# A change to a kernel

A Trainium2 kernel in raw Bass. Each change is traced through the code before it is run; then its result is given, and at the end why.

## The inputs

From the reference program:

~~~python
kernel_name = 'mk_gnn_resnorm_d2_gnn_r8_e57a64'
~~~

The reference program's inputs, by name, type and shape:

~~~text
x: float32 [12500, 64]
src: int32 [400000]
dst: int32 [400000]
L0_gnn_W1: float32 [128, 64]
L0_gnn_b1: float32 [64]
L0_gnn_W2: float32 [64, 64]
L0_gnn_b2: float32 [64]
L1_gnn_W: float32 [64, 256]
L1_gnn_att_src: float32 [1, 4, 64]
L1_gnn_att_dst: float32 [1, 4, 64]
L1_gnn_bias: float32 [64]
~~~

## The kernel

This version passes the check below. Parts that the changes do not touch are left out, as marked.

~~~python
import concourse.bass as bass
from concourse import mybir
from contextlib import ExitStack
N, E, D, H = 12500, 400000, 64, 4
P = 128
NB = -(-N // P)
LAST = N - (NB - 1) * P
TG = 8
GE = TG * P
GS = 8
TS = TG * GS
NT = E // P
NG = -(-E // GE)
NS = -(-NG // GS)
G = NS * GS
T = G * TG
EP = T * P
XW = D + 1 + H
UW = H * (D + 1)
YW = UW + H + 1
BIG = 2.0 ** 100
STEPS = G + NB - 1
AHEAD = 2 * GS - 1
PAST = AHEAD + 1
BF = 3 * D
PADNODE = 1000000
NC = -(-NT // P)
RL = NT - (NC - 1) * P
# ... lines 29 to 35 stand in the diff
    f32, i32, bf16 = mybir.dt.float32, mybir.dt.int32, mybir.dt.bfloat16
    ALU, ACT, AX = mybir.AluOpType, mybir.ActivationFunctionType, mybir.AxisListType
    ds = bass.ds
    ctx = ExitStack()
    with ctx:
        def sb(name, shape, dt=f32):
            return ctx.enter_context(nc.sbuf_tensor(name, shape, dt))
        def sem(name):
            return ctx.enter_context(nc.semaphore(name))
        state = sb("state", [P, NB * UW])
        big = sb("big", [P, 2 * TS * XW + NB * XW])
        x1 = big[:, 2 * TS * XW:].rearrange("p (b d) -> p b d", d=XW)
        S = sb("S", [P, 4 * TG, P], bf16)
        ST = sb("ST", [P, TG, P], bf16)
        Y = sb("Y", [P, TG, YW])
        rowD = sb("rowD", [32, GE], i32)
        rowX = sb("rowX", [P, GE + 1])
        rowR = rowX[0:32, :]
        rowA = sb("rowA", [P, GE])
# ... lines 55 to 60 left out
        ident = sb("ident", [P, P])
        identb = sb("identb", [P, P], bf16)
        iotaf = rowX[:, 0:P]
# ... lines 64 to 66 left out
        adst = sb("adst", [P, NB, H])
        adp = sb("adp", [P, NB, 3, H], bf16)
        Mx = sb("Mx", [P, NB, H])
# ... lines 70 to 75 left out
        warm = sb("warm", [P, 2])
        dd = sb("dd", [P, 2, H])
# ... lines 78 to 97 stand in the diff
        b2r = Yf[0:1, 0:2 * TG * D].rearrange("p (a c) -> p a c", a=2)
        b2p = Yf[0:1, 2 * TG * D:2 * TG * D + 3 * TG * D // 2].bitcast(bf16).rearrange("p (k c) -> p k c", k=3)
        pu = ctx.enter_context(nc.psum_tensor("pu", [P, 2 * 512], f32))
        ps = [ctx.enter_context(nc.psum_tensor(f"ps{i}", [P, 512], f32)) for i in range(6)]
        ps += [pu[:, 0:512], pu[:, 512:1024]]
# ... lines 103 to 109 stand in the diff
        g1 = big[:, 0:2 * TS * XW].rearrange("p (t d) -> p t d", d=XW)
        h1 = Yf[:, 0:TG * D].rearrange("p (t d) -> p t d", d=D)
        az1 = Yf[:, TG * D:2 * TG * D].rearrange("p (t d) -> p t d", d=D)
        az2 = Yf[:, 2 * TG * D:3 * TG * D]
        h2 = Yf[:, 3 * TG * D:4 * TG * D]
        h2p = rowX[:, 0:3 * TG * D // 2].bitcast(bf16).rearrange("p (k c) -> p k c", k=3)
        h1T = rowA[:, 0:4 * P].rearrange("p (t e) -> p t e", e=P)
        Sf = S[:, 2 * TG:4 * TG, :].rearrange("p t n -> p (t n)").bitcast(f32).rearrange("p (t n) -> p t n", n=P)
        rows_i = big[:, 0:NC * P].bitcast(i32)
# ... lines 119 to 126 stand in the diff
        dst_in = [sem("dst_in0"), sem("dst_in1")]
        gath = [[sem(f"gath{l}{p}") for p in range(2)] for l in range(2)]
        row_in = sem("row_in")
        fredge_flatd = sem("fredge_flatd")
        gdone = sem("gdone")
        LAGS = [{"rel": 0, "S": 0, "stp0": 0, "stp1": 0, "sts0": 0, "sts1": 0, "z0": 0, "z1": 0, "az0": 0,
# ... lines 133 to 137 left out
        L = [{n: sem(f"l{l}_{n}") for n in LAGS[l]} for l in range(2)]
# ... lines 139 to 164 left out
        def prime(eng, l, names):
            for n in names.split():
                eng.sem_inc(L[l][n], PAST - LAGS[l][n])
        spl = sem("split")
# ... lines 169 to 179 stand in the diff
        block = ctx.enter_context(nc.Block())
        def supers(eng, body):
            with eng.Fori(0, NS // 2) as q:
# ... lines 183 to 186 left out
        def apart(eng):
            eng.sem_inc(idle, 1)
        def steps(eng, l, i, first, turn):
            apart(eng)
            with eng.Fori(0, GS) as r:
                g = i * GS + r
                b0 = eng.snap(first, min_val=0, max_val=NB - 1)
                b1 = eng.value_load(Bt[0:1, ds(g + (AHEAD + 1), 1)], min_val=0, max_val=NB - 1)
# ... lines 195 to 197 left out
        def first_block(eng, name):
            first = eng.alloc_register(name)
            eng.reg_mov(first, eng.value_load(Bt[0:1, AHEAD:AHEAD + 1], min_val=0, max_val=NB - 1))
            return first
# ... lines 202 to 236 stand in the diff
                    sp.wait_ge(gdone, i + (l * NS + 1))
                    sp.dma_start(idx[:, half, :], srcT_dram[:, ds(i * TS, TS)]).then_inc(idx_in[half], 16)
# ... lines 239 to 246 left out
                if l:
# ... lines 248 to 265 stand in the diff
                           allow_small_or_imprecise_dtypes=True).then_inc(s["cst"], 1)
            nc.gpsimd.iota(blk[:, :], [[P, NB]], base=0, channel_multiplier=0,
                           allow_small_or_imprecise_dtypes=True).then_inc(s["cst"], 1)
            nc.gpsimd.memset(ident[:, :], 0.0).then_inc(s["idn"], 1)
            pool.wait_ge(s["idn"], 1)
            nc.gpsimd.affine_select(out=ident[:, :], in_=ident[:, :], compare_op=ALU.not_equal, fill=1.0,
# ... lines 272 to 282 stand in the diff
                    def steps_before(r):
                        gone = pool.value_load(Bt[0:1, ds(i * GS + r, 1)], min_val=0, max_val=NB - 1)
                        return pool.snap(i * GS + gone + (r + PAST - AHEAD))
                    free = steps_before(0)
                    for r in range(GS):
                        pool.wait_ge(L[l]["y1" if l else "z1"], free)
# ... lines 289 to 299 left out
        def _(dve):
            v = nc.vector
            count = [0]
            def link(ins):
                count[0] += 1
                ins.then_inc(vch, 1)
                dve.wait_ge(vch, count[0])
            link(v.memset(x0[:, NB - 1, :], 0.0))
            link(v.memset(onesb[:, :], 1.0))
# ... lines 309 to 318 stand in the diff
            dve.wait_ge(s["b_ld"], 16)
# ... lines 320 to 371 stand in the diff
                k.after("S", 1)
                v.tensor_scalar(rel[:, :], dstc[:, half, ds(k.r * TG, TG)], blk[:, ds(k.b, 1)], None,
                                ALU.subtract).then_inc(L[k.l]["rel"], 1)
                k.after("rel", 0)
                v.tensor_tensor(S[:, ds(buf, TG), :], iotas[k.l][:, :].unsqueeze(1).to_broadcast([P, TG, P]),
                                rel[:, :].unsqueeze(2).to_broadcast([P, TG, P]),
                                ALU.is_equal).then_inc(L[k.l]["S"], 1)
# ... lines 379 to 418 left out
            dve.sem_inc(fredge_flatd, 2)
# ... lines 420 to 422 left out
            dve.wait_ge(s["b2in"], 16)
            link(v.memset(Y[:, :, :], 0.0))
            dve.sem_inc(clean, 1)
            supers(dve, steps0)
# ... lines 427 to 462 stand in the diff
            link(v.tensor_tensor(adp[:, :, 2, :], Mx[:, :, :], adp[:, :, 1, :], ALU.subtract))
            link(v.tensor_tensor(Mx[:, :, :], x1[:, :, D + 1:XW], adst[:, :, :], ALU.add))
# ... lines 465 to 470 stand in the diff
            link(v.memset(rowR[:, GE:GE + 1], -BIG))
# ... lines 472 to 481 left out
            def maxima(i, q, half):
                def lk(n, ins):
                    ins.then_inc(dvs, 1)
                    dve.wait_ge(dvs, i * 8 + n)
# ... lines 486 to 538 left out
                        v.tensor_tensor(ab, ab, Tm[:, :, :], ALU.add).then_inc(m["acc"], 1)
# ... lines 540 to 595 left out
            def steps1(i, q, half):
# ... lines 597 to 599 left out
                dve.sem_inc(fredge_flatd, 1)
            supers(dve, steps1)
            tails(dve, 1, turn1(0))
            dve.wait_ge(L[1]["acc"], STEPS + PAST)
# ... lines 604 to 650 stand in the diff
                hot = S[:, ds(buf, TG), :]
                for h in range(2):
                    k.after(f"sts{h}", 1)
                    o = ps[h][:, 0:2 * P].bitcast(bf16)
                    for t in range(4):
                        last = t_.transpose(o[:, t * P:t * P + P], hot[:, h * 4 + t, :], identb[:, :])
                    last.then_inc(L[k.l][f"stp{h}"], 1)
            def turn0(half):
                m = L[0]
                def turn(k):
                    if k.has(3):
# ... lines 662 to 665 left out
                        for t in range(TG):
                            last = t_.matmul(ps[6][:, 0:BF].rearrange("p (k d) -> p k d", k=3), hot[:, t, :],
# ... lines 668 to 671 left out
                    if k.has(1):
                        k.after("hts", 2)
                        for h in range(2):
                            k.after(f"h{h}", 1)
                            for j in range(2):
                                last = t_.transpose(ps[2][:, (h * 2 + j) * P:(h * 2 + j) * P + P],
# ... lines 678 to 680 left out
                    if k.has(0):
                        for h in range(2):
                            k.after(f"sts{h}", 0)
                            for j in range(3):
                                t_.matmul(ps[4 + h][:, 0:256], identb[:, :],
                                          g0[:, ds(k.r * TG + (half * TS + 4 * h), 4), j, :], start=(j == 0),
                                          stop=False, skip_group_check=True)
# ... lines 688 to 694 stand in the diff
                        k.after("h2", 2)
                        t_.matmul(ps[7][:, :], onesb[:, :], b2q[:, :], start=True, stop=False,
                                  skip_group_check=True)
                        k.after("hts", 1)
                        for j in range(4):
                            last = t_.matmul(ps[7][:, j * P:j * P + P], h1T[:, j, :], w2d[:, :], start=False,
# ... lines 701 to 704 left out
            def steps0(i, q, half):
                pe.wait_ge(gath[0][half], q * (16 * TS) + 16 * TS)
                pe.sem_inc(gdone, 1)
                steps(pe, 0, i, first0, turn0(half))
            pe.wait_ge(s["b2in"], 16)
            pe.wait_ge(s["idb"], 1)
            prime(pe, 0, "stp0 stp1 htp z0 z1 U z2")
            pe.sem_inc(gdone, 2)
# ... lines 713 to 728 stand in the diff
                apart(pe)
                for j in range(TG):
                    last = t_.transpose(ps[3 + j // 4][0:32, (j % 4) * P:(j % 4) * P + P], edgeA[:, j, :], ident[:, :])
                last.then_inc(sgp, 1)
# ... lines 733 to 737 left out
                for j in range(TG):
                    last = t_.transpose(ps[3][:, 256 + j * GS:256 + j * GS + GS],
# ... lines 740 to 749 left out
            def turn(k):
# ... lines 751 to 763 left out
                if k.has(0):
# ... lines 765 to 767 left out
                    for t in range(TG):
                        last = t_.matmul(ps[2][:, t * 3 * H:(t + 1) * 3 * H], ST[:, t, :], dests,
                                         start=True, stop=True)
                    last.then_inc(L[1]["ad"], 1)
# ... lines 772 to 775 left out
            prime(pe, 1, "stp ad U0 U1")
# ... lines 777 to 805 stand in the diff
                              a[0:(NC - 1) * P * P].rearrange("(c p e) -> p c e", p=P, e=P)
# ... lines 807 to 823 stand in the diff
                    k.after(f"stp{h}", 0)
                    a_.copy(ST[:, h * 4:h * 4 + 4, :],
                            ps[h][:, 0:2 * P].bitcast(bf16).rearrange("p (t n) -> p t n", t=4)
                            ).then_inc(L[k.l][f"sts{h}"], 1)
            def turn0(k):
# ... lines 829 to 847 left out
                if k.has(1):
                    k.after("z2", 1)
                    a_.mul(az2, ps[7][:, :], 0.01).then_inc(m["az2"], 1)
# ... lines 851 to 853 left out
            prime(act, 0, "sts0 sts1 hts az0 az1 az2 hi mid")
# ... lines 855 to 867 stand in the diff
                k.after(f"U{h}", back + 1)
                at = act_tiles.back(back - max(k.tail, 0))
                a_.copy(Y[:, h * 4:h * 4 + 4, UW:YW], edgeE[:, ds(at + h * 4, 4), :])
                a_.copy(Sf[:, h * 4:h * 4 + 4, :], S[:, ds(((k.sn + back) % 2) * TG + 4 * h, 4), :]
                        ).then_inc(L[1][f"sf{h}"], 1)
# ... lines 873 to 906 left out
            act.wait_ge(clean, 2)
# ... lines 908 to 917 stand in the diff
    import numpy as _np
# ... lines 919 to 935 left out
~~~

## The check

Each version is built for the chip and then run in the instruction-level simulator with its race detector on. The run must end, and the outputs must be finite and agree with the reference within bounds. A version can fail by a data race, a semaphore race, a deadlock, NaN or inf, wrong values, a read of memory that it has not written, or a refusal by the build. The simulator fills memory that was never written with NaN and refuses most reads of bytes that still belong to an earlier tile.

## Change 1, to the kernel above

~~~diff
--- before.py
+++ after.py
@@ -29,7 +29,10 @@
 NU = -(-NC // 4)
 NCH = 7
 BC = NB // NCH
-LN_OPS = 7
+PAIRS = NB // 2
+FOURS = -(-NB // 4)
+XCUT = [0, 32, 64, NB]
+QCUT = [0, 32, 64, 80, NB]
 EPS = 1e-5
 def build(nc, x, src, dst, W1, b1, W2, b2, W, att_src, att_dst, bias, out, q_dram, x_dram, srcT_dram,
           dstT_dram, dst_dram):
@@ -78,20 +81,17 @@
         ee = sb("ee", [P, 2, H])
         Tm = sb("Tm", [P, H, D + 1])
         usum = Tm[:, 0, 0:D]
-        ones = rowX[0:1, 0:P]
-        wsb = rowA[0:D, 0:H * D]
-        attb = rowA[0:D, H * D:3 * H * D].rearrange("p (a c) -> p a c", a=2)
+        wsb = rowA[:, 0:H * D]
+        attb = rowA[:, H * D:3 * H * D].rearrange("p (a c) -> p a c", a=2)
         w1 = rowA[0:D + 1, 3 * H * D:3 * H * D + 2 * D]
-        va = rowA[0:D, 3 * H * D + 2 * D:3 * H * D + 2 * D + 2 * H]
+        va2 = rowA[:, 3 * H * D + 2 * D:3 * H * D + 2 * D + 4 * H]
         mv = edgeA[:, :, :].rearrange("p j c -> p (j c)")
         mean, var = mv[:, 0:NB], mv[:, NB:2 * NB]
         max_flat = edgeM[:, :, :].rearrange("p t h -> p (t h)")
         edge_flat = edgeE[:, :, :].rearrange("p t h -> p (t h)")
-        stT = max_flat[0:D + 1, 0:2 * P].rearrange("p (a b) -> p a b", a=2)
         b2q = max_flat[0:3, 2 * P:2 * P + TG * D // 2].bitcast(bf16)
         wf = max_flat[:, 0:2 * D].rearrange("p (a d) -> p a d", a=2)
-        biasr = edge_flat[0:1, 0:D]
-        st2 = edge_flat[:, 0:2 * D + 2].rearrange("p (b d) -> p b d", b=2)
+        biasb = edge_flat[:, 400:400 + D]
         w2d = edge_flat[:, 2 * D + 2:4 * D + 2]
         onesb = edge_flat[0:3, 4 * D + 2:4 * D + 2 + P // 2].bitcast(bf16)
         Yf = Y[:, :, :].rearrange("p t d -> p (t d)")
@@ -103,7 +103,7 @@
         iotas = [ps[3][:, 0:P], ps[5][:, 0:P]]
         wb = ps[1][:, 0:TG * H].rearrange("p (t h) -> p t h", h=H)
         x0 = state[:, 0:NB * D].rearrange("p (b d) -> p b d", d=D)
-        pq = state[:, NB * D:4 * NB * D].bitcast(bf16).rearrange("p (b k c) -> p b k c", k=3, c=2 * D)
+        pq = state[:, NB * D:4 * NB * D].bitcast(bf16).rearrange("p (x b k d) -> p x b k d", x=2, k=3, d=D)
         acc = state[:, :].rearrange("p (b h d) -> p b h d", h=H, d=D + 1)
         g0 = big[:, 0:TS * BF].bitcast(bf16).rearrange("p (t k d) -> p t k d", k=3, d=D)
         g0r = big[:, 0:TS * BF].bitcast(bf16).rearrange("p (t d) -> p t d", d=BF)
@@ -119,8 +119,12 @@
         rows_f = big[:, NC * P:2 * NC * P]
         srcT = big[:, 2 * NC * P:2 * NC * P + T].bitcast(i32)
         dstT = big[:, 2 * NC * P + T:2 * NC * P + 2 * T]
-        ln_t = big[:, 0:BC * D].rearrange("p (b d) -> p b d", d=D)
-        res = rowX[:, 0:4 * D].rearrange("p (b c) -> p b c", b=2)
+        ln_t = [big[:, c * BC * D:(c + 1) * BC * D].rearrange("p (b d) -> p b d", d=D) for c in range(2)]
+        spare = 2 * NC * P + 2 * T
+        stT = [big[0:D + 1, spare + 4 * P * k:spare + 4 * P * (k + 1)] for k in range(2)]
+        res = [big[:, spare + 4 * P * k:spare + 4 * P * (k + 1)] for k in range(2, 4)]
+        xT = [rowA[:, 0:BC // 2 * P], rowX[:, 0:BC // 2 * P]]
+        o2 = [Yf[:, k * 512:(k + 1) * 512] for k in range(4)]
         names = "idb b2 b2in load clr wf pad cst idn b_ld bt rows_in rf rt rc q_out t_out d_out".split()
         s = {n: sem("s_" + n) for n in names}
         idx_in = [sem("idx_in0"), sem("idx_in1")]
@@ -169,11 +173,14 @@
         clean = sem("clean")
         dvs = sem("sg_chain")
         sgp, sgv = sem("sg_pe"), sem("sg_dve")
-        lnv = sem("ln_dve")
-        lna = sem("ln_act")
+        centred, squared, spread, rooted, normed = [sem(f"ln_{n}") for n in "centred squared spread rooted normed".split()]
+        w1_in, w1_ok = sem("w1_in"), sem("w1_ok")
+        x1_ok = sem("x1_ok")
+        x_in = [sem(f"x_in{k}") for k in range(3)]
         vch = sem("dve_chain")
-        tab0, tab1, fin = [{n: sem(f"{t}_{n}") for n in "st tp tc m v".split()}
-                           for t in ("tab0", "tab1", "fin")]
+        tab0 = {n: sem(f"tab0_{n}") for n in "tp tc m p0 r p1 v".split()}
+        tab1 = {n: sem(f"tab1_{n}") for n in "tp tc m v".split()}
+        fin = {n: sem(f"fin_{n}") for n in "st tp tc m v".split()}
         idle = sem("idle")
         x_out = sem("x_out")
         o_out = sem("o_out")
@@ -202,35 +209,44 @@
         @block.sync
         def _(sp):
             xr = x[0:(NB - 1) * P, :].rearrange("(b p) d -> p b d", p=P)
+            sp.dma_start(w1[0:D, 0:D], W1[0:D, :]).then_inc(w1_in, 16)
+            sp.dma_start(w1[0:D, D:2 * D], W1[D:2 * D, :]).then_inc(w1_in, 16)
+            sp.dma_start(w1[D:D + 1, 0:D], b1.rearrange("(a d) -> a d", a=1)).then_inc(w1_in, 16)
+            for k in range(3):
+                top = min(XCUT[k + 1], NB - 1)
+                sp.dma_start(x0[:, XCUT[k]:top, :], xr[:, XCUT[k]:top, :]).then_inc(x_in[k], 16)
             sp.wait_ge(s["clr"], 1)
-            sp.dma_start(x0[:, 0:NB - 1, :], xr).then_inc(s["load"], 16)
-            sp.dma_start(x0[0:LAST, NB - 1, :], x[(NB - 1) * P:N, :]).then_inc(s["load"], 16)
-            sp.dma_start(w1[0:D, 0:D], W1[0:D, :]).then_inc(s["load"], 16)
-            sp.dma_start(w1[0:D, D:2 * D], W1[D:2 * D, :]).then_inc(s["load"], 16)
-            sp.dma_start(w1[D:D + 1, 0:D], b1.rearrange("(a d) -> a d", a=1)).then_inc(s["load"], 16)
+            sp.dma_start(x0[0:LAST, NB - 1, :], x[(NB - 1) * P:N, :]).then_inc(x_in[2], 16)
             for h in range(2):
                 sp.dma_start(w2d[h * D:(h + 1) * D, h * D:(h + 1) * D], W2[:, :]).then_inc(s["load"], 16)
             sp.dma_start(b2r[:, 0, 0:D], b2.rearrange("(a d) -> a d", a=1)).then_inc(s["load"], 16)
-            sp.dma_start(wsb[:, :], W[:, :]).then_inc(s["load"], 16)
-            sp.dma_start(attb[:, 0, :], att_src.rearrange("a h d -> a (h d)").to_broadcast([D, H * D])
+            for h in range(2):
+                sp.dma_start(wsb[h * D:(h + 1) * D, :], W[:, :]).then_inc(s["load"], 16)
+            sp.dma_start(biasb[:, :], bias.rearrange("(a d) -> a d", a=1).to_broadcast([P, D])).then_inc(s["load"], 16)
+            sp.dma_start(attb[:, 0, :], att_src.rearrange("a h d -> a (h d)").to_broadcast([P, H * D])
                          ).then_inc(s["load"], 16)
-            sp.dma_start(attb[:, 1, :], att_dst.rearrange("a h d -> a (h d)").to_broadcast([D, H * D])
+            sp.dma_start(attb[:, 1, :], att_dst.rearrange("a h d -> a (h d)").to_broadcast([P, H * D])
                          ).then_inc(s["load"], 16)
             sp.dma_start(dst_dram[0:E].rearrange("(a c) -> a c", a=16),
                          dst.rearrange("(a c) -> a c", a=16)).then_inc(s["d_out"], 16)
             sp.wait_ge(s["pad"], 1)
             sp.dma_start(dst_dram[E:EP].rearrange("(a c) -> a c", a=2),
                          rowD[0:2, 0:(EP - E) // 2]).then_inc(s["d_out"], 16)
+            def q_chunk(k):
+                sp.wait_ge(tab0["v"], -(-QCUT[k + 1] // 4))
+                sp.dma_start(q_dram.rearrange("(b p) d -> p b d", p=P)[:, QCUT[k]:QCUT[k + 1], :],
+                             pq[:, 1, QCUT[k]:QCUT[k + 1], :, :].rearrange("p b k d -> p b (k d)")
+                             ).then_inc(s["q_out"], 16)
+            q_chunk(0)
+            q_chunk(1)
             sp.wait_ge(s["rc"], NU)
             sp.dma_start(srcT_dram[:, :], srcT).then_inc(s["t_out"], 16)
+            q_chunk(2)
+            sp.wait_ge(s["b2"], 1)
+            sp.dma_start(b2q[:, :], b2p[0:1, :, :]).then_inc(s["b2in"], 16)
             sp.wait_ge(s["rc"], 2 * NU)
             sp.dma_start(dstT_dram[:, :], dstT).then_inc(s["t_out"], 16)
-            sp.wait_ge(s["b2"], 1)
-            sp.dma_start(b2q[:, :], b2p[0:1, :, :]).then_inc(s["b2in"], 16)
-            sp.wait_ge(tab0["v"], NB // 2 + 1)
-            for k in range(3):
-                sp.dma_start(q_dram.rearrange("(b p) d -> p b d", p=P)[:, :, k * D:(k + 1) * D],
-                             pq[:, :, k, D:2 * D]).then_inc(s["q_out"], 16)
+            q_chunk(3)
             sp.wait_ge(s["t_out"], 32)
             for l in range(2):
                 def chunk(i, q, half):
@@ -248,18 +264,22 @@
                     sp.wait_ge(s["d_out"], 32)
                 supers(sp, chunk)
                 if l == 0:
-                    sp.wait_ge(tab1["v"], 2 * (NB // 2) + 1)
-                    sp.dma_start(x_dram.rearrange("(b p) d -> p b d", p=P), x1).then_inc(x_out, 16)
-            sp.wait_ge(L[1]["acc"], STEPS + PAST)
+                    for c in range(NCH):
+                        sp.wait_ge(x1_ok, c + 1)
+                        sp.wait_ge(tab1["v"], c + 1)
+                        sp.dma_start(x_dram.rearrange("(b p) d -> p b d", p=P)[:, c * BC:(c + 1) * BC, :],
+                                     x1[:, c * BC:(c + 1) * BC, :]).then_inc(x_out, 16)
+            sp.wait_ge(L[1]["y1"], STEPS + PAST)
             for h in range(H):
                 sp.dma_start(wf[(h % 2) * D:(h % 2 + 1) * D, h // 2, :], W[:, h * D:(h + 1) * D]
                              ).then_inc(s["wf"], 16)
-            sp.dma_start(biasr[:, :], bias.rearrange("(a d) -> a d", a=1)).then_inc(s["wf"], 16)
-            sp.wait_ge(lnv, 2 * NCH * LN_OPS)
-            sp.dma_start(out[0:(NB - 1) * P, :].rearrange("(b p) d -> p b d", p=P),
-                         x1[:, 0:NB - 1, 0:D]).then_inc(o_out, 16)
+            for c in range(NCH):
+                sp.wait_ge(normed, NCH + c + 1)
+                top = min((c + 1) * BC, NB - 1)
+                sp.dma_start(out[c * BC * P:top * P, :].rearrange("(b p) d -> p b d", p=P),
+                             x1[:, c * BC:top, 0:D]).then_inc(o_out, 16)
             sp.dma_start(out[(NB - 1) * P:N, :], x1[0:LAST, NB - 1, 0:D]).then_inc(o_out, 16)
-            sp.wait_ge(o_out, 32)
+            sp.wait_ge(o_out, 16 * (NCH + 1))
         @block.gpsimd
         def _(pool):
             nc.gpsimd.iota(iotaf[:, :], [[1, P]], base=0, channel_multiplier=0,
@@ -272,11 +292,11 @@
                                     base=0, pattern=[[-1, P]], channel_multiplier=1).then_inc(s["idn"], 1)
             for l in range(2):
                 if l == 0:
-                    pool.wait_ge(s["q_out"], 48)
+                    pool.wait_ge(s["q_out"], 16 * (len(QCUT) - 1))
                     pool.wait_ge(s["bt"], 2)
                     pool.wait_ge(s["t_out"], 32)
                 else:
-                    pool.wait_ge(x_out, 16)
+                    pool.wait_ge(x_out, 16 * NCH)
                 def gathers(i, q, half):
                     n = q + 1 + (0 if l == 0 else (NS - NS // 2 if half == 0 else NS // 2))
                     pool.wait_ge(idx_in[half], n * 16)
@@ -309,10 +329,10 @@
             link(v.memset(w2d[:, :], 0.0))
             v.memset(w1[D:D + 1, D:2 * D], 0.0).then_inc(s["clr"], 1)
             v.memset(rowD[:, :], PADNODE).then_inc(s["pad"], 1)
-            link(v.memset(st2[:, :, D:D + 1], 1.0))
+            for k in range(2):
+                link(v.memset(stT[k][D:D + 1, :], 1.0))
+            link(v.memset(va2[:, :], 0.0))
             link(v.memset(S[:, :, :], 0.0))
-            for t in (tab0, tab1, fin):
-                dve.sem_inc(t["v"], 1)
             dve.sem_inc(sgv, 1)
             link(v.memset(srcT[:, NT:T], 0))
             link(v.memset(dstT[:, NT:T], float(PADNODE)))
@@ -320,52 +340,54 @@
             v.memset(Bt[0:1, 0:AHEAD], 0).then_inc(s["bt"], 1)
             link(v.tensor_scalar(Bt[0:1, AHEAD:AHEAD + NG], Bt[0:1, AHEAD:AHEAD + NG], 7, None, ALU.arith_shift_right))
             v.memset(Bt[0:1, AHEAD + NG:AHEAD + G + 1], NB - 1).then_inc(s["bt"], 1)
-            for k in range(2):
+            dve.wait_ge(s["cst"], 2)
+            dve.wait_ge(s["idn"], 2)
+            link(v.tensor_copy(iotas[0][:, :], iotaf[:, :]))
+            v.tensor_copy(identb[:, :], ident[:, :]).then_inc(s["idb"], 1)
+            dve.wait_ge(w1_in, 48)
+            v.tensor_tensor(w1[0:D, 0:D], w1[0:D, 0:D], w1[0:D, D:2 * D], ALU.subtract).then_inc(w1_ok, 1)
+            def rows(k):
                 dve.wait_ge(s["rows_in"], 32 * (k + 1))
                 if k:
                     dve.wait_ge(s["rt"], NU)
                 link(v.tensor_copy(rows_f[:, 0:(NC - 1) * P], rows_i[:, 0:(NC - 1) * P]))
                 v.tensor_copy(rows_f[0:RL, (NC - 1) * P:NC * P],
                               rows_i[0:RL, (NC - 1) * P:NC * P]).then_inc(s["rf"], 1)
-            dve.wait_ge(s["load"], 11 * 16)
-            link(v.tensor_tensor(w1[0:D, 0:D], w1[0:D, 0:D], w1[0:D, D:2 * D], ALU.subtract))
-            for k in range(2):
-                link(v.tensor_tensor(attb[:, k, :], attb[:, k, :], wsb[:, :], ALU.mult))
-                link(v.tensor_reduce(va[:, k * H:(k + 1) * H],
-                                     attb[:, k, :].rearrange("p (h d) -> p h d", h=H), AX.X, ALU.add))
-            link(v.tensor_copy(b2r[:, 1, :].rearrange("p (t d) -> p t d", d=D),
-                               b2r[:, 0:1, 0:D].to_broadcast([1, TG, D])))
-            link(v.tensor_copy(b2p[:, 0, :], b2r[:, 1, :]))
-            link(v.tensor_tensor(b2r[:, 1, :], b2r[:, 1, :], b2p[:, 0, :], ALU.subtract))
-            link(v.tensor_copy(b2p[:, 1, :], b2r[:, 1, :]))
-            v.tensor_tensor(b2p[:, 2, :], b2r[:, 1, :], b2p[:, 1, :], ALU.subtract).then_inc(s["b2"], 1)
-            def passes(t, give, receive):
-                give(0)
-                with dve.Fori(0, NB // 2 - 1) as k:
-                    dve.wait_ge(t["tp"], k + 1)
-                    give(k + 1)
-                    dve.wait_ge(t["m"], k + 1)
-                    receive(k)
-                dve.wait_ge(t["m"], NB // 2)
-                receive(NB // 2 - 1)
-            dve.wait_ge(s["cst"], 2)
-            dve.wait_ge(s["idn"], 2)
-            link(v.tensor_copy(iotas[0][:, :], iotaf[:, :]))
-            v.tensor_copy(identb[:, :], ident[:, :]).then_inc(s["idb"], 1)
-            def give0(k):
-                v.tensor_copy(st2[:, :, 0:D], x0[:, ds(k * 2, 2), :]).then_inc(tab0["st"], 1)
-            def receive0(k):
-                pv = ps[5][:, 0:4 * D].rearrange("p (b c) -> p b c", b=2)
-                def part(n):
-                    return pq[:, ds(k * 2, 2), n, :]
-                def split(n, ins):
-                    ins.then_inc(spl, 1)
-                    dve.wait_ge(spl, k * 3 + n)
-                split(1, v.tensor_copy(part(0), pv))
-                split(2, v.tensor_tensor(res, pv, part(0), ALU.subtract))
-                split(3, v.tensor_copy(part(1), res))
-                v.tensor_tensor(part(2), res, part(1), ALU.subtract).then_inc(tab0["v"], 1)
-            passes(tab0, give0, receive0)
+            def weights():
+                dve.wait_ge(s["load"], 8 * 16)
+                for k in range(2):
+                    link(v.tensor_tensor(attb[:, k, :], attb[:, k, :], wsb[:, :], ALU.mult))
+                    for u in range(2):
+                        link(v.tensor_reduce(va2[u * D:(u + 1) * D, (u * 2 + k) * H:(u * 2 + k + 1) * H],
+                                             attb[u * D:(u + 1) * D, k, :].rearrange("p (h d) -> p h d", h=H),
+                                             AX.X, ALU.add))
+                link(v.tensor_copy(b2r[:, 1, :].rearrange("p (t d) -> p t d", d=D),
+                                   b2r[:, 0:1, 0:D].to_broadcast([1, TG, D])))
+                link(v.tensor_copy(b2p[:, 0, :], b2r[:, 1, :]))
+                link(v.tensor_tensor(b2r[:, 1, :], b2r[:, 1, :], b2p[:, 0, :], ALU.subtract))
+                link(v.tensor_copy(b2p[:, 1, :], b2r[:, 1, :]))
+                v.tensor_tensor(b2p[:, 2, :], b2r[:, 1, :], b2p[:, 1, :], ALU.subtract).then_inc(s["b2"], 1)
+            def four(ap, n):
+                return ap[:, 0:n * P].rearrange("p (b x d) -> p x b d", x=2, d=D)
+            for k in range(FOURS + 1):
+                if k < FOURS:
+                    n = min(4, NB - k * 4)
+                    dve.wait_ge(tab0["p0"], k + 1)
+                    if k >= 2:
+                        dve.wait_ge(tab0["v"], k - 1)
+                    v.tensor_tensor(four(res[k % 2], n), four(ps[5 + k % 2 * 2], n), pq[:, :, k * 4:k * 4 + n, 0, :],
+                                    ALU.subtract).then_inc(tab0["r"], 1)
+                if k:
+                    n = min(4, NB - (k - 1) * 4)
+                    dve.wait_ge(tab0["p1"], k)
+                    v.tensor_tensor(pq[:, :, k * 4 - 4:k * 4 - 4 + n, 2, :], four(res[(k - 1) % 2], n),
+                                    pq[:, :, k * 4 - 4:k * 4 - 4 + n, 1, :], ALU.subtract).then_inc(tab0["v"], 1)
+                if k == 6:
+                    rows(0)
+                if k == 12:
+                    weights()
+                if k == 15:
+                    rows(1)
             def hv(ap, h):
                 return ap[:, h * 4:(h + 1) * 4, :]
             def onehot(k, half, buf):
@@ -427,36 +449,39 @@
             tails(dve, 0, turn0(0))
             dve.wait_ge(L[0]["acc"], STEPS + PAST)
             link(v.memset(x1[:, :, D:D + 1], 1.0))
-            def norm(first, y, o):
-                base = first
-                with dve.Fori(0, NCH) as c:
-                    yy = y(c)
-                    mm = mean[:, ds(c * BC, BC)]
-                    vv = var[:, ds(c * BC, BC)]
-                    k = [0]
-                    def lk(ins):
-                        k[0] += 1
-                        ins.then_inc(lnv, 1)
-                        dve.wait_ge(lnv, c * LN_OPS + (base * NCH * LN_OPS + k[0]))
-                    lk(v.tensor_reduce(mm, yy, AX.X, ALU.add))
-                    lk(v.tensor_scalar(mm, mm, 1.0 / D, None, ALU.mult))
-                    lk(v.tensor_tensor(yy, yy, mm.unsqueeze(2).to_broadcast([P, BC, D]), ALU.subtract))
-                    lk(v.tensor_tensor(ln_t, yy, yy, ALU.mult))
-                    lk(v.tensor_reduce(vv, ln_t, AX.X, ALU.add))
-                    v.tensor_scalar(vv, vv, 1.0 / D, EPS, ALU.mult, ALU.add).then_inc(lna, 1)
-                    dve.wait_ge(lna, c * 2 + (base * 2 * NCH + 2))
-                    apart(dve)
-                    lk(v.reciprocal(vv, vv))
-                    lk(v.tensor_tensor(o(c), yy, vv.unsqueeze(2).to_broadcast([P, BC, D]), ALU.mult))
-            norm(0, lambda c: x0[:, ds(c * BC, BC), :], lambda c: x1[:, ds(c * BC, BC), 0:D])
-            def give1(k):
-                v.tensor_copy(st2[:, :, 0:D], x1[:, ds(k * 2, 2), 0:D]).then_inc(tab1["st"], 1)
-            def receive1(k):
-                pv = ps[5][:, 0:4 * H].rearrange("p (b c) -> p b c", b=2)
-                v.tensor_copy(x1[:, ds(k * 2, 2), D + 1:XW], pv[:, :, 0:H]).then_inc(tab1["v"], 1)
-                v.tensor_copy(adst[:, ds(k * 2, 2), :], pv[:, :, H:2 * H]).then_inc(tab1["v"], 1)
-            passes(tab1, give1, receive1)
-            dve.wait_ge(tab1["v"], 2 * (NB // 2) + 1)
+            def chunk_of(ap, c):
+                return ap[:, c * BC:(c + 1) * BC]
+            def centre(y, c, base):
+                mm = mean[:, c * BC:(c + 1) * BC]
+                link(v.tensor_reduce(mm, y, AX.X, ALU.add))
+                link(v.tensor_scalar(mm, mm, 1.0 / D, None, ALU.mult))
+                v.tensor_tensor(y, y, mm.unsqueeze(2).to_broadcast([P, BC, D]), ALU.subtract).then_inc(centred, 1)
+            def spreads(c, base):
+                vv = var[:, c * BC:(c + 1) * BC]
+                dve.wait_ge(squared, base + c + 1)
+                link(v.tensor_reduce(vv, ln_t[c % 2], AX.X, ALU.add))
+                v.tensor_scalar(vv, vv, 1.0 / D, EPS, ALU.mult, ALU.add).then_inc(spread, 1)
+            def scale(y, c, base):
+                vv = var[:, c * BC:(c + 1) * BC]
+                dve.wait_ge(rooted, base + c + 1)
+                link(v.reciprocal(vv, vv))
+                v.tensor_tensor(y, y, vv.unsqueeze(2).to_broadcast([P, BC, D]), ALU.mult).then_inc(normed, 1)
+            def logits(c):
+                dve.wait_ge(tab1["m"], c + 1)
+                po = ps[6 + c % 2][:, 0:BC * 2 * H].rearrange("p (b e) -> p b e", e=2 * H)
+                v.tensor_copy(adst[:, c * BC:(c + 1) * BC, :], po[:, :, H:2 * H])
+                v.tensor_copy(x1[:, c * BC:(c + 1) * BC, D + 1:XW], po[:, :, 0:H]).then_inc(tab1["v"], 1)
+            centre(chunk_of(x0, 0), 0, 0)
+            for c in range(NCH):
+                if c + 1 < NCH:
+                    centre(chunk_of(x0, c + 1), c + 1, 0)
+                spreads(c, 0)
+                if c:
+                    logits(c - 1)
+                scale(chunk_of(x0, c), c, 0)
+            logits(NCH - 1)
+            dve.wait_ge(tab1["v"], NCH)
+            dve.wait_ge(x1_ok, NCH)
             link(v.tensor_copy(adp[:, :, 0, :], adst[:, :, :]))
             link(v.tensor_tensor(Mx[:, :, :], adst[:, :, :], adp[:, :, 0, :], ALU.subtract))
             link(v.tensor_copy(adp[:, :, 1, :], Mx[:, :, :]))
@@ -465,6 +490,7 @@
             link(v.scalar_tensor_tensor(Mx[:, :, :], Mx[:, :, :], 0.2, Mx[:, :, :], ALU.mult, ALU.max))
             for h in range(H):
                 link(v.tensor_copy(acc[:, :, h, :], x1[:, :, 0:D + 1]))
+            link(v.tensor_tensor(x1[:, :, 0:D], x1[:, :, 0:D], biasb.unsqueeze(1).to_broadcast([P, NB, D]), ALU.add))
             link(v.memset(S[:, :, :], 0.0))
             link(v.tensor_copy(iotas[1][:, :], iotas[0][:, :]))
             link(v.memset(rowR[:, 0:1], -BIG))
@@ -604,47 +630,71 @@
             link(v.tensor_scalar(Mx[:, :, :], acc[:, :, :, D], 1e-16, None, ALU.add))
             link(v.reciprocal(Mx[:, :, :], Mx[:, :, :]))
             link(v.tensor_scalar(Mx[:, :, :], Mx[:, :, :], 1.0 / H, None, ALU.mult))
-            link(v.memset(ones[:, :], 1.0))
-            o2 = Y[:, 0:2, 0:H * D].rearrange("p t (h d) -> p t h d", h=H)
-            def give2(k):
-                for t in range(2):
-                    a = v.tensor_tensor(o2[:, t], acc[:, ds(k * 2 + t, 1), :, 0:D].rearrange("p b h d -> p (b h) d"),
-                                        Mx[:, ds(k * 2 + t, 1), :].rearrange("p b h -> p (b h)").unsqueeze(2)
-                                        .to_broadcast([P, H, D]), ALU.mult)
-                a.then_inc(fin["st"], 1)
-            def receive2(k):
-                v.tensor_tensor(x1[:, ds(k * 2, 2), 0:D], x1[:, ds(k * 2, 2), 0:D],
-                                ps[6][:, 0:2 * D].rearrange("p (b d) -> p b d", b=2), ALU.add).then_inc(fin["v"], 1)
-            passes(fin, give2, receive2)
-            dve.wait_ge(fin["v"], NB // 2 + 1)
-            norm(1, lambda c: x1[:, ds(c * BC, BC), 0:D], lambda c: x1[:, ds(c * BC, BC), 0:D])
+            def heads(j):
+                if j >= 4:
+                    dve.wait_ge(fin["tp"], j - 3)
+                v.tensor_tensor(o2[j % 4].rearrange("p (b h d) -> p b h d", b=2, h=H), acc[:, j * 2:j * 2 + 2, :, 0:D],
+                                Mx[:, j * 2:j * 2 + 2, :].unsqueeze(3).to_broadcast([P, 2, H, D]), ALU.mult
+                                ).then_inc(fin["st"], 1)
+            def residual(g):
+                n = min(8, NB - g * 8)
+                dve.wait_ge(fin["m"], g * 4 + n // 2)
+                v.tensor_tensor(x1[:, g * 8:g * 8 + n, 0:D], x1[:, g * 8:g * 8 + n, 0:D],
+                                ps[6 + g % 2][:, 0:n * D].rearrange("p (b d) -> p b d", d=D), ALU.add
+                                ).then_inc(fin["v"], 1)
+            ready_at = {(c * BC + BC - 1) // 8 * 4 + 5: c for c in range(NCH)}
+            for j in range(-2, max(ready_at) + 3):
+                if j + 2 < PAIRS:
+                    heads(j + 2)
+                if j % 4 == 1 and 0 <= (j - 5) // 4 <= (PAIRS - 1) // 4:
+                    residual((j - 5) // 4)
+                if j in ready_at:
+                    c = ready_at[j]
+                    dve.wait_ge(fin["v"], (c * BC + BC - 1) // 8 + 1)
+                    centre(chunk_of(x1, c)[:, :, 0:D], c, NCH)
+                if j - 1 in ready_at:
+                    spreads(ready_at[j - 1], NCH)
+                if j - 2 in ready_at:
+                    y = chunk_of(x1, ready_at[j - 2])[:, :, 0:D]
+                    scale(y, ready_at[j - 2], NCH)
         @block.tensor
         def _(pe):
             t_ = nc.tensor
             pe.wait_ge(s["idn"], 2)
-            for k in range(2):
+            def index_rows(k, q):
                 pe.wait_ge(s["rf"], k + 1)
-                for c in range(NC):
+                u = k * NU + q
+                if u >= 2:
+                    pe.wait_ge(s["rc"], u - 1)
+                for c in range(q * 4, min(q * 4 + 4, NC)):
                     n = P if c < NC - 1 else RL
-                    u, j = k * NU + c // 4, c % 4
-                    if j == 0 and u >= 2:
-                        pe.wait_ge(s["rc"], u - 1)
-                    last = t_.transpose(ps[u % 2][:, j * P:j * P + n], rows_f[0:n, c * P:c * P + P],
+                    last = t_.transpose(ps[u % 2][:, c % 4 * P:c % 4 * P + n], rows_f[0:n, c * P:c * P + P],
                                         ident[0:n, 0:n])
-                    if j == 3 or c == NC - 1:
-                        last.then_inc(s["rt"], 1)
-            pe.wait_ge(s["load"], 11 * 16)
-            with pe.Fori(0, NB // 2) as k:
-                pe.wait_ge(tab0["st"], k + 1)
-                for j in range(2):
-                    last = t_.transpose(ps[4][0:D + 1, j * P:j * P + P], st2[:, j, :], ident[:, :])
-                last.then_inc(tab0["tp"], 1)
-                pe.wait_ge(tab0["tc"], k + 1)
-                pe.wait_ge(tab0["v"], k + 1)
-                for j in range(2):
-                    last = t_.matmul(ps[5][:, j * 2 * D:(j + 1) * 2 * D], stT[:, j, :], w1[:, :],
-                                     start=True, stop=True)
-                last.then_inc(tab0["m"], 1)
+                last.then_inc(s["rt"], 1)
+            for k in range(FOURS + 1):
+                if k < FOURS:
+                    if k * 4 in XCUT:
+                        pe.wait_ge(x_in[XCUT.index(k * 4)], 32 if XCUT.index(k * 4) == 2 else 16)
+                    if k >= 2:
+                        pe.wait_ge(tab0["tc"], k - 1)
+                    for b in range(k * 4, min(k * 4 + 4, NB)):
+                        last = t_.transpose(ps[4 + k % 2 * 2][0:D, b % 4 * P:b % 4 * P + P], x0[:, b, :], ident[:, :])
+                    last.then_inc(tab0["tp"], 1)
+                if k:
+                    a = k - 1
+                    if a == 0:
+                        pe.wait_ge(w1_ok, 1)
+                    pe.wait_ge(tab0["tc"], k)
+                    if a >= 2:
+                        pe.wait_ge(tab0["r"], a - 1)
+                    for b in range(a * 4, min(a * 4 + 4, NB)):
+                        last = t_.matmul(ps[5 + a % 2 * 2][:, b % 4 * P:b % 4 * P + P],
+                                         stT[a % 2][:, b % 4 * P:b % 4 * P + P], w1[:, :], start=True, stop=True)
+                    last.then_inc(tab0["m"], 1)
+                    if 9 <= a < 9 + NU:
+                        index_rows(0, a - 9)
+                    if 17 <= a < 17 + NU:
+                        index_rows(1, a - 17)
             pe.wait_ge(s["bt"], 2)
             def transposes(k, buf):
                 k.after("S", 0)
@@ -688,7 +738,7 @@
                             for t in range(4):
                                 for j in range(3):
                                     last = t_.matmul(ps[4 + h][:, t * D:t * D + D], ST[:, h * 4 + t, :],
-                                                     pq[:, ds(k.b, 1), j, 0:D], start=False,
+                                                     pq[:, 0, ds(k.b, 1), j, :], start=False,
                                                      stop=(t == 3 and j == 2), skip_group_check=True)
                             last.then_inc(m[f"z{h}"], 1)
                     if k.has(1):
@@ -713,16 +763,23 @@
             pe.wait_ge(clean, 1)
             supers(pe, steps0)
             tails(pe, 0, turn0(0))
-            with pe.Fori(0, NB // 2) as k:
-                pe.wait_ge(tab1["st"], k + 1)
-                apart(pe)
-                for j in range(2):
-                    last = t_.transpose(ps[4][0:D, j * P:j * P + P], st2[:, j, 0:D], ident[:, :])
-                last.then_inc(tab1["tp"], 1)
-                pe.wait_ge(tab1["tc"], k + 1)
-                pe.wait_ge(tab1["v"], k * 2 + 1)
-                for j in range(2):
-                    last = t_.matmul(ps[5][:, j * 2 * H:(j + 1) * 2 * H], stT[0:D, j, :], va[:, :], start=True, stop=True)
+            for c in range(NCH):
+                pe.wait_ge(normed, c + 1)
+                for h, us in enumerate((range(0, 4), range(4, BC // 2))):
+                    if c:
+                        pe.wait_ge(tab1["tc"], c * 2 - 1 + h)
+                    for u in us:
+                        last = t_.transpose(ps[4 + h][:, u % 4 * P:u % 4 * P + P],
+                                            x0[:, c * BC + u * 2:c * BC + u * 2 + 2, :]
+                                            .rearrange("p b d -> p (b d)"), ident[:, :])
+                    last.then_inc(tab1["tp"], 1)
+                if c >= 2:
+                    pe.wait_ge(tab1["v"], c - 1)
+                for h, us in enumerate((range(0, 4), range(4, BC // 2))):
+                    pe.wait_ge(tab1["tc"], c * 2 + 1 + h)
+                    for u in us:
+                        last = t_.matmul(ps[6 + c % 2][:, u * 4 * H:(u + 1) * 4 * H], xT[c % 2][:, u * P:u * P + P],
+                                         va2[:, :], start=True, stop=True)
                 last.then_inc(tab1["m"], 1)
             def turns(i):
                 pe.wait_ge(sgv, i * 4 + 2)
@@ -777,29 +834,33 @@
             pe.wait_ge(clean, 2)
             supers(pe, steps1)
             tails(pe, 1, turn)
-            pe.wait_ge(s["wf"], 16 * (H + 1))
-            with pe.Fori(0, NB // 2) as k:
-                pe.wait_ge(fin["st"], k + 1)
-                for j in range(2):
-                    for u in range(2):
-                        last = t_.transpose(ps[4][:, (j * 2 + u) * P:(j * 2 + u + 1) * P],
-                                            Y[:, j, u * P:u * P + P], ident[:, :])
-                last.then_inc(fin["tp"], 1)
-                pe.wait_ge(fin["tc"], k + 1)
-                pe.wait_ge(fin["v"], k + 1)
-                for j in range(2):
-                    o = ps[6][:, j * D:j * D + D]
-                    t_.matmul(o, Sf[:, j * 2, :], wf[:, 0, :], start=True, stop=False)
-                    t_.matmul(o, Sf[:, j * 2 + 1, :], wf[:, 1, :], start=False, stop=False)
-                    last = t_.matmul(o, ones[:, :], biasr[:, :], start=False, stop=True)
-                last.then_inc(fin["m"], 1)
+            pe.wait_ge(s["wf"], 16 * H)
+            for j in range(PAIRS + 1):
+                if j < PAIRS:
+                    pe.wait_ge(fin["st"], j + 1)
+                    if j >= 2:
+                        pe.wait_ge(fin["tc"], j - 1)
+                    for u in range(4):
+                        last = t_.transpose(ps[4 + j % 2][:, u * P:u * P + P], o2[j % 4][:, u * P:u * P + P], ident[:, :])
+                    last.then_inc(fin["tp"], 1)
+                if j:
+                    a = j - 1
+                    pe.wait_ge(fin["tc"], a + 1)
+                    if a % 4 == 0 and a >= 8:
+                        pe.wait_ge(fin["v"], a // 4 - 1)
+                    for t in range(2):
+                        o = ps[6 + a // 4 % 2][:, (a % 4 * 2 + t) * D:(a % 4 * 2 + t + 1) * D]
+                        t_.matmul(o, Sf[:, a % 2 * 4 + t * 2, :], wf[:, 0, :], start=True, stop=False)
+                        last = t_.matmul(o, Sf[:, a % 2 * 4 + t * 2 + 1, :], wf[:, 1, :], start=False, stop=True)
+                    last.then_inc(fin["m"], 1)
         @block.scalar
         def _(act):
             a_ = nc.scalar
             with nc.allow_non_contiguous_dma(reason="one destination per group"):
                 act.dma_start(Bt[0:1, AHEAD:AHEAD + NG], dst.rearrange("(g e) -> g e", e=64)[0::GE // 64, 0:1]
                               .rearrange("g e -> e g")).then_inc(s["b_ld"], 16)
-            for k, a in enumerate((src, dst)):
+            def rows(k):
+                a = (src, dst)[k]
                 if k:
                     act.wait_ge(s["rf"], 1)
                 act.dma_start(rows_i[:, 0:(NC - 1) * P].rearrange("p (c e) -> p c e", e=P),
@@ -807,17 +868,38 @@
                               ).then_inc(s["rows_in"], 16)
                 act.dma_start(rows_i[0:RL, (NC - 1) * P:NC * P],
                               a[(NC - 1) * P * P:E].rearrange("(p e) -> p e", e=P)).then_inc(s["rows_in"], 16)
-            for k, table in enumerate((srcT, dstT)):
-                for q in range(NU):
-                    act.wait_ge(s["rt"], k * NU + q + 1)
-                    n = min(4 * P, NT - q * 4 * P)
-                    a_.copy(table[:, q * 4 * P:q * 4 * P + n], ps[(k * NU + q) % 2][:, 0:n]).then_inc(s["rc"], 1)
-            def copied(m, rows):
-                with act.Fori(0, NB // 2) as k:
-                    act.wait_ge(m["tp"], k + 1)
-                    a_.copy(stT[0:rows, :, :], ps[4][0:rows, 0:2 * P].rearrange("p (a b) -> p a b", a=2)
-                            ).then_inc(m["tc"], 1)
-            copied(tab0, D + 1)
+            def index_rows(k, q):
+                act.wait_ge(s["rt"], k * NU + q + 1)
+                n = min(4 * P, NT - q * 4 * P)
+                a_.copy((srcT, dstT)[k][:, q * 4 * P:q * 4 * P + n], ps[(k * NU + q) % 2][:, 0:n]
+                        ).then_inc(s["rc"], 1)
+            def four(ap, n):
+                return ap[:, 0:n * P].rearrange("p (b x d) -> p x b d", x=2, d=D)
+            for k in range(FOURS + 2):
+                if k < FOURS:
+                    n = min(4, NB - k * 4)
+                    act.wait_ge(tab0["tp"], k + 1)
+                    if k >= 2:
+                        act.wait_ge(tab0["m"], k - 1)
+                    a_.copy(stT[k % 2][0:D, 0:n * P], ps[4 + k % 2 * 2][0:D, 0:n * P]).then_inc(tab0["tc"], 1)
+                if 1 <= k <= FOURS:
+                    a = k - 1
+                    n = min(4, NB - a * 4)
+                    act.wait_ge(tab0["m"], a + 1)
+                    a_.copy(pq[:, :, a * 4:a * 4 + n, 0, :], four(ps[5 + a % 2 * 2], n)).then_inc(tab0["p0"], 1)
+                if k >= 2:
+                    a = k - 2
+                    n = min(4, NB - a * 4)
+                    act.wait_ge(tab0["r"], a + 1)
+                    a_.copy(pq[:, :, a * 4:a * 4 + n, 1, :], four(res[a % 2], n)).then_inc(tab0["p1"], 1)
+                if k == 2:
+                    rows(0)
+                if k == 9:
+                    rows(1)
+                if 10 <= k < 10 + NU:
+                    index_rows(0, k - 10)
+                if 18 <= k < 18 + NU:
+                    index_rows(1, k - 18)
             act.wait_ge(s["bt"], 2)
             def to_sbuf(k):
                 for h in range(2):
@@ -855,13 +937,28 @@
             act.wait_ge(clean, 1)
             supers(act, steps0)
             tails(act, 0, turn0)
-            def roots(base):
-                with act.Fori(0, NCH) as c:
-                    act.wait_ge(lna, c * 2 + (base * 2 * NCH + 1))
-                    vv = var[:, ds(c * BC, BC)]
-                    a_.activation(vv, vv, ACT.Sqrt).then_inc(lna, 1)
-            roots(0)
-            copied(tab1, D)
+            def square(y, c, base):
+                act.wait_ge(centred, base + c + 1)
+                if c >= 2:
+                    act.wait_ge(spread, base + c - 1)
+                a_.activation(ln_t[c % 2], y, ACT.Square).then_inc(squared, 1)
+            def root(c, base):
+                vv = var[:, c * BC:(c + 1) * BC]
+                act.wait_ge(spread, base + c + 1)
+                a_.activation(vv, vv, ACT.Sqrt).then_inc(rooted, 1)
+            square(x0[:, 0:BC, :], 0, 0)
+            for c in range(NCH):
+                if c + 1 < NCH:
+                    square(x0[:, (c + 1) * BC:(c + 2) * BC, :], c + 1, 0)
+                root(c, 0)
+                act.wait_ge(normed, c + 1)
+                a_.copy(x1[:, c * BC:(c + 1) * BC, 0:D], x0[:, c * BC:(c + 1) * BC, :]).then_inc(x1_ok, 1)
+                for h, us in enumerate((range(0, 4), range(4, BC // 2))):
+                    act.wait_ge(tab1["tp"], c * 2 + 1 + h)
+                    if c >= 2:
+                        act.wait_ge(tab1["m"], c - 1)
+                    a_.copy(xT[c % 2][:, us[0] * P:(us[-1] + 1) * P], ps[4 + h][:, 0:len(us) * P]
+                            ).then_inc(tab1["tc"], 1)
             act_tiles = Past(act, "act_tile", 2, 2 * TS - TG)
             act_blocks = Past(act, "act_block", 3, NB - 1)
             def ends(k, h, back):
@@ -908,10 +1005,19 @@
             act.wait_ge(sgv, 5)
             supers(act, steps1)
             tails(act, 1, turn1(0))
-            with act.Fori(0, NB // 2) as k:
-                act.wait_ge(fin["tp"], k + 1)
-                a_.copy(Sf[:, 0:4, :], ps[4][:, :].rearrange("p (t n) -> p t n", t=4)).then_inc(fin["tc"], 1)
-            roots(1)
+            ready_at = {(c * BC + BC - 1) // 8 * 4 + 5: c for c in range(NCH)}
+            for j in range(max(ready_at) + 2):
+                if j < PAIRS:
+                    act.wait_ge(fin["tp"], j + 1)
+                    if j >= 2:
+                        act.wait_ge(fin["m"], j - 1)
+                    a_.copy(Sf[:, j % 2 * 4:j % 2 * 4 + 4, :], ps[4 + j % 2][:, :].rearrange("p (t n) -> p t n", t=4)
+                            ).then_inc(fin["tc"], 1)
+                if j in ready_at:
+                    c = ready_at[j]
+                    square(x1[:, c * BC:(c + 1) * BC, 0:D], c, NCH)
+                if j - 1 in ready_at:
+                    root(ready_at[j - 1], NCH)
 _IN = ["x", "src", "dst", "L0_gnn_W1", "L0_gnn_b1", "L0_gnn_W2", "L0_gnn_b2", "L1_gnn_W", "L1_gnn_att_src",
        "L1_gnn_att_dst", "L1_gnn_bias"]
 def kernel(**inputs):
~~~

### Trace

1. Hunks in order.
 - Constants: `PAIRS`=49, `FOURS`=25, `XCUT`, `QCUT`. With NB=98: BC=14, NC=25, RL=53, NU=7, T=3136.
 - Views: `wsb`, `attb` on 128 partitions; `va2`=`rowA[:, 896:912]`; `biasb` in `edge_flat` 400:464; `pq` reordered x,b,k,d; two `ln_t`; `stT`, `res` in `big` from `spare`; `xT` in `rowA`/`rowX`; `o2` in `Yf`.
 - Semaphores: `centred`, `squared`, `spread`, `rooted`, `normed`, `w1_in`, `w1_ok`, `x1_ok`, `x_in`, new `tab0` keys.
 - Sync: x loads in cuts, `q_chunk`, seven `x_dram` stores, seven `out` stores.
 - Pool: waits 64 on `q_out`, 112 on `x_out`.
 - Vector: unrolled table 0, chunked norm, `logits`, an in-place bias add on `x1`, unrolled tail.
 - Tensor and scalar: matching unrolled loops over ps[4] to ps[7], with `index_rows` woven in.

2. Space in `big`: the width is 2·64·69 + 98·69 = 8832 + 6762 = 15594 words. `spare` = 6400 + 6272 = 12672; four 512-word pieces end at 14720, inside. `g0` covers 0:12288, below `spare`. `x1` starts at 8832 and overlaps `stT`/`res`, but `x1` is first written after layer 0. `xT[0]` is `rowA` 0:896 and stops just before `va2`; `h1T` takes 0:512, after `weights()` used `wsb` and `attb`. These views fit.

3. Loads. `x_in[0]`, `x_in[1]` reach 16; `x_in[2]` gets blocks 64:97 and the last block, 32. The tensor queue waits at k=0, 8 and 16, with 32 for index 2. Block 97 is zeroed before `clr`, and its load follows `sp.wait_ge(s["clr"], 1)`. `load` now counts 2+1+2+1+2 = 8 transfers, equal to `8 * 16`. `w1_in` counts three, 48. Each count matches.

4. Table 0, k=0: transposes to ps[4], `tp`=1; scalar copies to `stT[0]`, `tc`=1. k=1: transposes to ps[6], then waits `tc`≥1 and multiplies into ps[5], `m`=1. Scalar at k=1 copies part 0, `p0`=1; vector subtracts to `res[0]`, `r`=1. Scalar at k=2 writes part 1, `p1`=1, and vector at k=1 writes part 2, `v`=1. Can this lock? Scalar k=2 first needs `tp`≥3 and `m`≥1; the tensor queue at k=2 needs `tc`≥1 for the transposes, already present. No cycle. The ones row of `stT` is memset before vector signals `w1_ok`, which the first matmul waits for.

5. Reuse of ps[5]: a=2 waits `r`≥1, and `r` follows `p0`, so both readers are past. `res[0]` at k=2 waits `v`≥1, whose producer waited `p1`≥1. For k=24, n=2, all slices stop at 98. Vector operands here have one PSUM input at most, which is legal.

6. Index rows. Scalar issues `rows(0)` at k=2; vector converts at k=6; tensor uses them from a=9 (k=10); scalar evacuates at k=10..16. Vector `rows(1)` at k=15 needs `rt`≥7, given at tensor k=16 (a=15). That needs `tc`≥16 (scalar k=15), `r`≥14 (vector k=13) and `rc`≥5 (scalar k=14). All precede without vector k=16. The second set runs at a=17..23 and scalar k=18..24. Sync waits `tab0["v"]` 8 and 16, then `rc` 7, `v` 20, `b2` (vector k=12), `rc` 14, `v` 25. Progress holds, and `q_out` sums to 64, the value Pool waits for.

7. Norm and table 1. c=0: `centre` on x0, `centred`=1; scalar squares into `ln_t[0]`; `spread`, `rooted`, `normed` become 1. Square c=2 waits `spread`≥1, so `ln_t[0]` was consumed. Tensor c=1, h=0 waits `tc`≥1; h=1 waits ≥2; each is exactly the copy that read that bank. Scalar's `xT[0]` at c=2 waits `m`≥1; ps[6] at c=2 waits `v`≥1. Columns: a pair gives 16 logits, block 0 from partitions 0:64 and block 1 from 64:128, matching the `va2` quadrants. `adst` gets columns 4:8, and `x1` gets 0:4. This agrees.

8. State aliasing: `acc` covers x0. Before `link(v.tensor_copy(acc[:, :, h, :], ...))` vector waits `tab1["v"]`≥7 (tensor reads done) and `x1_ok`≥7 (scalar reads done). Closed by those two waits.

9. Who still reads `x1` when vector adds the bias? The new line is `link(v.tensor_tensor(x1[:, :, 0:D], x1[:, :, 0:D], biasb..., ALU.add))`. The readers include the sync stores `sp.dma_start(x_dram..., x1[:, c * BC:(c + 1) * BC, :]).then_inc(x_out, 16)`, c=0..6. For c=6 the store is issued after `x1_ok`≥7 and `tab1["v"]`≥7. Vector passes the same two values and goes on through `adp`, `Mx` and `acc` to the add. These are parallel branches from the same events.

10. Does anything join them? The end of a store is reported only on `x_out`. The only waiter printed is `pool.wait_ge(x_out, 16 * NCH)`. Between `dve.wait_ge(x1_ok, NCH)` and the add, every vector instruction is a `link`, which waits on `vch`, incremented by vector alone. That stretch is printed without gaps, and none of it waits on Pool. Before this change vector wrote `x1` only in the tail of layer 1, after the gathers had been consumed, so no such wait was needed then.

11. Could the intervening work count as order? Four copies of 98·65 elements take several microseconds each, so the stores may well have finished and the values may come out right. Time is not a semaphore edge, though. The Trainium skill's DMA page says the full completion increment is what shows that a transfer has landed, and the overview calls unsynchronised concurrent access a real hazard. The overlap is real: columns 0:64 of every block are read by the store and written by the add. If the add overtook a store, the gathered rows would carry the bias too.

12. Tail. `heads(4)` waits `tp`≥1, the transposes of `o2[0]`. Transpose j=2 into ps[4] waits `tc`≥1, and the `Sf` copy j=2 waits `m`≥1. Group g=2 in ps[6] starts at a=8 and waits `v`≥1. The residual for g=12 has n=2 and waits `m`≥49. `ready_at` runs from 9 (c=0) to 53 (c=6). The vector loop reaches 55 for `scale`, and scalar's reaches 54 for `root`. `o_out` sums to 8·16 = 128, as waited for. The `wf` load now waits `y1`; the readers of `edgeM` are in omitted lines, so nothing is decided there.

13. Weighing: the set-up, index and norm counts hold, and no operand seen breaks a rule. The one fault is the in-place bias add against the `x_dram` stores reading `x1`, unordered on every schedule. Wrong values would be possible only with slow stores. The forecast is that the race detector reports a read by DMA against a vector write on `x1`.

Verdict before the run: it fails with a data race (chance of passing: 7 in 100).

### Result

The version failed with a data race.

~~~text
RaceCondition: Single-core race (core 0)
WRITE(big) without proper synchronization with prior op READ(big) that updates x_out to 16, but this WRITE only waited on x_out >= 0. The prior op is SDMA packets on HWDGE queue of SP (qSPDynamicHW) engines 0,1,2,3,4,5,6,7,8,9,10,11,12,13,14,15 (#120 on engine 0).
Prior Instruction I-121 :  SP DMACopy wait:S[tab1_v]>=1 out=[dt.float32@x_dram_set:[[69, 128], [8832, 14], [1, 69]]] in=[dt.float32@big_set+8832:[[15594, 128], [69, 14], [1, 69]]] queue=qSPDynamicHW mode=Copy oob_is_err=True cce_op=AluOpType.bypass single_packet=False ant_dge_precooked=True  update:S[x_out]+=16
Current Instruction I-3087 : DVE TensorTensor wait:S[dve_chain]>=69 out=[dt.float32@big_set+8832:[[15594, 128], [69, 98], [1, 64]]] in=[dt.float32@big_set+8832:[[15594, 128], [69, 98], [1, 64]], dt.float32@edgeE_set+400:[[640, 128], [0, 98], [1, 64]]] op=AluOpType.add  update:S[dve_chain]++1
~~~

## Trying a fix

Steps 9 and 10 found this fault. Prior I-121 is SP's c=0 store, `tab1_v`>=1, reading 14 blocks from `big`+8832; current I-3087 is the vector bias add over 98 blocks, waiting only `dve_chain`>=69 and `x_out`>=0. Vector must wait for all seven stores, 112.

~~~diff
--- before.py
+++ after.py
@@ -491,4 +491,5 @@
             for h in range(H):
                 link(v.tensor_copy(acc[:, :, h, :], x1[:, :, 0:D + 1]))
+            dve.wait_ge(x_out, 16 * NCH)
             link(v.tensor_tensor(x1[:, :, 0:D], x1[:, :, 0:D], biasb.unsqueeze(1).to_broadcast([P, NB, D]), ALU.add))
             link(v.memset(S[:, :, :], 0.0))
~~~

Seven stores add 16 each, so 112 is reached only when every read of `x1` has ended, and the add then follows. The stores need `x1_ok` and `tab1["v"]` up to 7, both complete before vector reaches the new wait, so no cycle arises. The remaining risk is a fault the first report hid, such as the `wf` load over `edgeM` after `y1`, whose readers are left out; the printed tail counts agree. Chance of passing: 85 in 100.

The patched version passed the check.

The run confirms that the wait removes the reported race and that 112 is reached without a deadlock; the patched version was not run on a chip. The patch cures the fault and keeps the chunked stores and the in-place add. It gives up only the freedom of the add, and of the vector work behind it such as the `S` memset, to run beside the last stores. The `edgeM` risk in the forecast rests on left-out lines.

## Why change 1 failed

The rule that decides the case comes from the Trainium skill's page on DMA: only the full completion increment shows that a DMA is finished. The values that let a store start say nothing about its end.

In the old kernel the bias entered through a late matmul. No printed vector write to `x1` came between its store and the gathers, and Pool waited for `x_out`.

Nothing orders the pair on a chip either, so a store that is overtaken would put biased features into `x_dram` (not run).

The trace in hindsight. The forecast was right. Steps 9 and 10 decided it: the stores and the add branch from the same events, and no vector wait names `x_out`. Step 9 spelled out chunk 6, while its c=0..6 also covers chunk 0, the one reported.

Step 10 has one false sentence: "Before this change vector wrote `x1` only in the tail of layer 1". The old code also wrote it in `norm(0, ...)`, in `receive1` and in the memset of column D (which the change keeps), all before the store; what was new is a write soon after it.

Step 1 counts seven `out` stores; there are eight, seven in the loop and one for the last block, as step 12's 8·16 has it. The pass of the patched version settles for the simulator that the lines of steps 2 to 7 and 12 hide no second failure. That includes the `wf` load over `edgeM`, whose readers step 12 left to omitted lines.

To carry over. When a change adds a compute engine's write to bytes that a sync DMA stores out, check that the write is ordered after that store's full completion count, by the writing engine's own wait or through another engine that has waited for it. A wait for the values that let the store begin does not order its end.
